# A change to a kernel

A Trainium2 kernel in raw Bass. Each change is traced through the code before it is run; then its result is given, and at the end why.

## The inputs

From the reference program:

~~~python
kernel_name = 'mk_perceiver_d1_seqx_r8_d2a0ea'
~~~

The reference program's inputs, by name, type and shape:

~~~text
x: float32 [128, 32, 128]
ctx_768: float32 [128, 257, 96]
L0_xattn_Wq: float32 [128, 1024]
L0_xattn_Wk: float32 [96, 1024]
L0_xattn_Wv: float32 [96, 1024]
L0_xattn_Wo: float32 [1024, 128]
L0_xattn_bo: float32 [128]
L0_attn_mix_k: float32 [1, 1, 128]
L0_attn_mix_v: float32 [1, 1, 128]
L0_attn_mix_r: float32 [1, 1, 128]
L0_attn_W_key: float32 [128, 128]
L0_attn_W_value: float32 [128, 128]
L0_attn_W_receptance: float32 [128, 128]
L0_attn_W_output: float32 [128, 128]
L0_attn_time_decay: float32 [16]
L0_attn_time_first: float32 [16]
L0_ffn_Wr: float32 [8, 128]
L0_ffn_br: float32 [8]
L0_ffn_W1: float32 [8, 512, 128]
L0_ffn_b1: float32 [8, 512]
L0_ffn_W2: float32 [8, 128, 512]
L0_ffn_b2: float32 [8, 128]
~~~

## The kernel

This version passes the check below. Parts that the changes do not touch are left out, as marked.

~~~python
from contextlib import ExitStack
import concourse.bass as bass
from concourse import mybir
ALU = mybir.AluOpType
ACT = mybir.ActivationFunctionType
AX = mybir.AxisListType
F32 = mybir.dt.float32
F16 = mybir.dt.float16
I32 = mybir.dt.int32
U32 = mybir.dt.uint32
P = 128
EPS = 1e-5
FMAX = 3.4028234663852886e38
def wait(eng, sem, value):
    if isinstance(value, int) and value <= 0:
        return
    eng.wait_ge(sem, value)
class Chain:
    def __init__(self, eng, sem):
        self.eng, self.sem, self.base, self.count = eng, sem, 0, 0
    def at(self, base):
        self.base, self.count = base, 0
    def link(self, ins):
        self.count += 1
        ins.then_inc(self.sem, 1)
        self.eng.wait_ge(self.sem, self.base + self.count)
    def mark(self, ins):
        self.count += 1
        ins.then_inc(self.sem, 1)
def perceiver_layer_kernel(nc, x, ctx, ctxT, WqT, WkT, WvT, Wo, bo, mixT, W4T, WrT, br, W1T, b1T_d, W2T, b2, out):
    B, N, C = x.shape
    _, M, CC = ctx.shape
    HD = WqT.shape[0]
    H = 16
    D = HD // H
    SCALE = float(D) ** -0.5
    TOK = B * N
    G = TOK // P
    GB = P // N
    QT = H * N // P
    Q = H * N
    MC = M // P
    LAST = M - 1
    assert M == MC * P + 1 and Q == 512
    NP2 = 2
    CH = 8
    CT = G // CH
    SEQ = CT * GB
    T = CT * P
    E = WrT.shape[1]
    FF = W1T.shape[2]
    FC = FF // P
    HS = C // H
    R3 = 3
    MG = 2
    MS = MG * GB
    MT = MG * P
    MCH = G // MG
    LR = R3 * QT
    RW = C + 3
    NT = G + E
    UN = 4
    PK = 8
    NK = NT // PK
    FAR = 1 << 20
    top = ExitStack()
    def sb(name, shape, dt=F32):
        return top.enter_context(nc.sbuf_tensor(name, shape, dt))
    def sem(name):
        return top.enter_context(nc.semaphore(name))
    with top:
        bank = [top.enter_context(nc.psum_tensor(f"bank{i}", [P, 512], F32)) for i in range(8)]
        R = sb("R", [P, G, RW])
        X = R[:, :, 0:C]
        identf = sb("identf", [P, P])
# ... lines 76 to 92 left out
        NQ = 4
        GQ = G // NQ
# ... lines 95 to 161 left out
        s_cTh = sem("s_cTh")
        s_z = [sem(f"s_z{i}") for i in range(NP2)]
        s_cT = sem("s_cT")
        s_q = sem("s_q")
        s_qh = sem("s_qh")
        s_ql = sem("s_ql")
        s_S = sem("s_S")
        s_nmax = sem("s_nmax")
        s_exp = sem("s_exp")
        s_rs = sem("s_rs")
        s_pn = sem("s_pn")
        s_ehi = sem("s_ehi")
        s_elo = sem("s_elo")
        s_left = sem("s_left")
        s_L12 = sem("s_L12")
        s_T = sem("s_T")
        s_Th = sem("s_Th")
        s_Tl = sem("s_Tl")
        s_PV = sem("s_PV")
        s_Oh = sem("s_Oh")
        s_Ol = sem("s_Ol")
        s_y = sem("s_y")
        s_res = sem("s_res")
        s_w2 = sem("s_w2")
        s_tab = sem("s_tab")
        s_texp = sem("s_texp")
        s_tdve = sem("s_tdve")
        s_m = {n: sem("m_" + n) for n in ("w", "zero", "stat", "mv", "rs", "rs2", "xd", "xn", "xT", "xc", "k", "v", "r", "ek", "er", "er1", "sum",
                                          "esum", "dx", "mdx", "xm", "ekv", "fab", "cs", "st", "scl", "sst", "dn", "num", "dm",
                                          "rec", "o", "y", "res", "stat3")}
        s_w3 = sem("s_w3")
        s_w3r = [sem(f"s_w3r{h}") for h in range(4)]
        s_w3h = sem("s_w3h")
# ... lines 195 to 207 left out
        s_store = [sem(f"s_store{u}") for u in range(4)]
        s_t = {n: sem("t_" + n) for n in ("xn", "xT", "xh", "xl", "h", "hr", "hh", "hl", "y", "yb", "out")}
        block = top.enter_context(nc.Block())
        arena = ExitStack()
        def asb(name, shape, dt=F32):
            return arena.enter_context(nc.sbuf_tensor(name, shape, dt))
        x1h = asb("x1h", [P, TOK], F16)
        x1l = asb("x1l", [P, TOK], F16)
        bob = asb("bob", [P, C])
        Ahi = asb("Ahi", [P, H, CC], F16)
        Alo = asb("Alo", [P, H, CC], F16)
        Bhi = asb("Bhi", [CC, H, C], F16)
        Blo = asb("Blo", [CC, H, C], F16)
        raw = asb("raw", [P, NP2, GB, MC, CC])
        NC8 = NP2 * GB
        chi = asb("chi", [P, NC8, MC, CC], F16)
        clo = asb("clo", [P, NC8, MC, CC], F16)
        c256 = asb("c256", [P, CC])
        c256h = asb("c256h", [P, CC], F16)
        c256l = asb("c256l", [P, CC], F16)
        rawT = asb("rawT", [CC, NP2, GB, M])
        Z = asb("Z", [P, NP2, GB, QT, CC], F16)
        MP = M + 1
        cT = asb("cT", [CC, 4, 2, MP], F16)
        qh = asb("qh", [CC, NP2, GB, Q], F16)
        ql = asb("ql", [CC, NP2, GB, Q], F16)
        nmax = asb("nmax", [P, NP2, QT])
        sums = asb("sums", [P, NP2, QT])
        rsum = asb("rsum", [P, NP2, QT])
        Pe = asb("Pe", [P, NP2, QT, M])
        Pn = asb("Pn", [P, NP2, QT, M])
        e12p = asb("e12p", [P, NP2, P], F16)
        Th = asb("Th", [P, NP2, MC, Q], F16)
        Tl = asb("Tl", [P, NP2, MC, Q], F16)
        L12 = asb("L12", [P, NP2, P], F16)
        Oh = asb("Oh", [CC, NP2, H, P], F16)
        Ol = asb("Ol", [CC, NP2, H, P], F16)
        warena = ExitStack()
        wqT = warena.enter_context(nc.sbuf_tensor("wqT", [P, H // 2, P], F32))
        wkT = warena.enter_context(nc.sbuf_tensor("wkT", [P, H // 2, CC], F32))
        wvT = warena.enter_context(nc.sbuf_tensor("wvT", [P, H // 2, CC], F32))
        wo_r = warena.enter_context(nc.sbuf_tensor("wo_r", [P, H // 2, C], F32))
        warena.close()
        arena.close()
        late = ExitStack()
        def lsb(name, shape, dt=F32):
            return late.enter_context(nc.sbuf_tensor(name, shape, dt))
        w1r = lsb("w1r", [P, E, FF])
        w2fr = lsb("w2fr", [P, E, FF])
# ... lines 257 to 279 left out
        before = lsb("before", [P, G, E])
# ... lines 281 to 297 left out
        hh = lsb("hh", [P, UN, FC, P], F16)
        hl = lsb("hl", [P, UN, FC, P], F16)
        yb = lsb("yb", [P, UN, C + 1])
        yout = lsb("yout", [P, UN, C])
# ... lines 302 to 304 left out
        zdram = nc.dram_tensor("last_rows", [R3, B, CC], F16, kind="Internal").ap()
        SB = (0, 1, 2, 0)
        xt_dram = x.rearrange("(g b) n c -> (b n) g c", b=GB)
        out_rows = out.rearrange("b n c -> (b n) c")
        sorted_rows = nc.dram_tensor("sorted_rows", [NT * P, RW], F32, kind="Internal").ap()
        ctx_main = ctx[:, 0:MC * P, :].rearrange("b (p s) c -> p b s c", s=MC)
        def heads(buf, k):
            return buf[:, :, :].rearrange("p (q two) c -> p two q c", two=2)[:, k % 2, 4 * (k // 2):4 * (k // 2) + 4, :]
        def where(it, j):
            return 8 * it + j, 2 * it + j // GB, j % GB, (j // GB) % NP2
        def pe_scores(n, par, b, s4, tiles):
            wait(nc.tensor, s_cTh, n + 1)
            wait(nc.tensor, s_cT, n + 1)
            for t in tiles:
                wait(nc.tensor, s_exp, QT * n + 1 if t == 3 else QT * (n - 1) + (t or 3) + 1)
                for k, (w, c) in enumerate(((qh, 0), (qh, 1), (ql, 0))):
                    last = nc.tensor.matmul(bank[SB[t]][:, 0:M], w[:, par, b, t * P:(t + 1) * P],
                                            cT[:, s4, c, 0:M], start=(k == 0), stop=(k == 2))
                last.then_inc(s_S, 1)
        QB = (0, 1, 2, 3)
        def pe_q(k, c, tok, b=3, free=None):
            wait(nc.tensor, s_ql, k if free is None else free)
            for hh in range(QT):
                h = QT * c + hh
                for k, (w, a) in enumerate(((Ahi, x1h), (Ahi, x1l), (Alo, x1h))):
                    last = nc.tensor.matmul(bank[b][0:CC, hh * P:(hh + 1) * P], w[:, h, :], a[:, tok],
                                            start=(k == 0), stop=(k == 2))
            last.then_inc(s_q, 1)
        def pe_pv(n, par, s8, gp, b, pairs):
            wait(nc.tensor, s_Ol, n)
            k = 0
            for w, p, s in ((chi, Th, s_Th), (clo, Th, None), (chi, Tl, s_Tl)):
                for c in range(MC):
                    if s is not None:
                        wait(nc.tensor, s, MC * n + c + 1)
                    nc.tensor.matmul(bank[6][0:CC, :], w[:, s8, c, :], p[:, par, c, :], start=(k == 0), stop=False)
                    k += 1
            wait(nc.tensor, s_L12, n + 1)
            if b == 0:
                wait(nc.tensor, s_z[gp], 16 * QT * pairs)
            for t in range(QT):
                last = nc.tensor.matmul(bank[6][0:CC, t * P:(t + 1) * P], Z[:, gp, b, t, :], L12[:, par, :],
                                        start=False, stop=(t == QT - 1))
            last.then_inc(s_PV, 1)
        def pe_y(n, part, par):
            wait(nc.tensor, s_res, n - 5)
            if n_static(n) == 5:
                wait(nc.tensor, s_abl, 8)
            for h in range(part * QT, part * QT + QT):
                for k, (o, w) in enumerate(((Oh, Bhi), (Oh, Blo), (Ol, Bhi))):
                    last = nc.tensor.matmul(bank[7][:, 512 - C:512], o[:, par, h, :], w[:, h, :],
                                            start=(h == part * QT and k == 0), stop=(h == part * QT + QT - 1 and k == 2))
            last.then_inc(s_y, 1)
        def pe_probsT(n, par, c):
            wait(nc.tensor, s_Tl, MC * (n - 1) + c + 1)
            for t in range(QT):
                last = nc.tensor.transpose(bank[4 + c][:, t * P:(t + 1) * P], Pn[:, par, t, c * P:(c + 1) * P],
                                           identf[:, :])
            last.then_inc(s_T, 1)
        def n_static(n):
            return n if isinstance(n, int) else None
        def exists(n, last=B):
            return not isinstance(n, int) or 0 <= n < last
        def pe_step(it, j):
            n, g, jj, gp = where(it, j)
            if exists(n + 1):
                if (j + 1) % GB == 0:
                    wait(nc.tensor, s_ql, n + 5)
                pe_scores(n + 1, ((j + 1) // GB) % NP2, (j + 1) % GB, (j + 1) % 4, (0, 1, 2))
            if exists(n + 5):
                pe_mix_free(it, j)
                pe_q(n + 5, (j + 1) % GB, bass.ds(P * (g + 1 + (jj + 1) // GB), P))
            if exists(n + 1):
                pe_scores(n + 1, ((j + 1) // GB) % NP2, (j + 1) % GB, (j + 1) % 4, (3,))
            if exists(n - 1):
                pe_pv(n - 1, (j - 1) % NP2, (j - 1) % NC8, ((j - 1) // GB) % NP2, (j - 1) % GB,
                      it + 1 + (j - 1) // NC8)
            if exists(n - 5):
                if jj == 1:
                    wait(nc.tensor, s_Ol, GB * g)
                wait(nc.tensor, s_L12, n if n_static(n) is None else min(n, B))
                pe_y(n, (jj + 3) % GB, gp if jj == 0 else 1 - gp)
            if exists(n):
                wait(nc.tensor, s_elo, n + 1)
                wait(nc.tensor, s_L12, n)
                nc.tensor.transpose(bankh[7][:, 0:P], e12p[:, n_par(j), :], ident[:, :]).then_inc(s_left, 1)
                wait(nc.tensor, s_pn, n + 1)
                pe_probsT(n, n_par(j), 0)
            pe_mix(it, j, n)
            pe_early(n)
            if exists(n):
                pe_probsT(n, n_par(j), 1)
        def chunk(it, back):
            c = it - back
            return c if exists(c, MCH) else None
        UNIT = {4: 1, 6: 2, 8: 3, 10: 4, 12: 5, 14: 6, 20: 7}
        def pe_early(n):
            n = n_static(n)
            if n is not None and -1 <= n < 3:
                k = n + 1
                wait(nc.tensor, s_ql, n + 6)
                wait(nc.tensor, s_wvo, 32)
                for a in range(4):
                    lo, pair = (k % 2) * D, k // 2 * 4 + a
                    last = nc.tensor.matmul(bank[3][0:CC, a * C:(a + 1) * C], wvT[lo:lo + D, pair, :],
                                            wo_r[lo:lo + D, pair, :], start=True, stop=True)
                last.then_inc(s_ab, 1)
            if n in UNIT:
                wait(nc.tensor, s_ql, n + 6)
                wait(nc.tensor, s_xn1, UNIT[n] + 1)
                pe_norm_T(UNIT[n] % 2, 3, s_x1T)
        def act_early(n):
            n = n_static(n)
            if n is not None and -1 <= n < 3:
                k = n + 1
                wait(nc.scalar, s_ab, 5 + k)
                nc.scalar.activation(heads(Bhi, k), bank[3][0:CC, :].rearrange("p (a c) -> p a c", a=4), ACT.Copy)\
                    .then_inc(s_abh, 1)
            if n in UNIT:
# ... lines 424 to 432 left out
        def act_x1h(u):
            wait(nc.scalar, s_x1T, u + 1)
            nc.scalar.activation(x1h[:, T * u:T * (u + 1)], bank[3][:, :], ACT.Copy).then_inc(s_x1h, 1)
        def dve_x1l(u):
            wait(nc.vector, s_x1h, u + 1)
            nc.vector.tensor_tensor(x1l[:, T * u:T * (u + 1)], bank[3][:, :], x1h[:, T * u:T * (u + 1)],
                                    ALU.subtract).then_inc(s_x1l, 1)
        def dve_moments1(groups):
            for k in groups:
                if k % GQ == 0:
                    nc.vector.wait_ge(s_x[k // GQ], 16)
                nc.vector.bn_stats(stats[:, k, :], X[:, k, :]).then_inc(s_ln, 1)
            for k in groups:
                nc.vector.wait_ge(s_ln, k + 1)
                nc.vector.bn_aggr(mv1[:, k, :], stats[:, k, :]).then_inc(s_mv1, 1)
        def dve_norm1(u):
            wait(nc.vector, s_x1T, u - 1)
            wait(nc.vector, s_rst1, u // 2 + 1)
            for t in range(CT):
                k = CT * u + t
                last = nc.vector.tensor_scalar(xn[:, u % 2, t, :], X[:, k, :], mv1[:, k, 0:1], rst1[:, k:k + 1],
                                               ALU.subtract, ALU.mult)
            last.then_inc(s_xn1, 1)
# ... lines 456 to 482 left out
        def dve_early_end(n):
            n = n_static(n)
            if n is not None and -1 <= n < 3:
                k = n + 1
                wait(nc.vector, s_abh, 5 + k)
                nc.vector.tensor_tensor(heads(Blo, k), bank[3][0:CC, :].rearrange("p (a c) -> p a c", a=4),
                                        heads(Bhi, k), ALU.subtract).then_inc(s_abl, 1)
            if n in UNIT:
                dve_x1l(UNIT[n])
# ... lines 492 to 509 left out
        def pool_bo(u):
            wait(nc.gpsimd, s_bob, 16)
            wait(nc.gpsimd, s_xn1, u + 1)
            xc = X[:, CT * u:CT * (u + 1), :]
            nc.gpsimd.tensor_tensor(xc, xc, bob[:, :].unsqueeze(1).broadcast_to([P, CT, C]), ALU.add).then_inc(s_bo, 1)
        def pool_early(n):
            n = n_static(n)
            if n in (2, 6, 10):
                pool_rstd1({2: 1, 6: 2, 10: 3}[n])
            if n in UNIT:
                pool_bo(UNIT[n])
            if n == 3:
                pool_tables()
        def pool_tables():
            nc.gpsimd.iota(tt[:, :], pattern=[[1, N + 1]], base=0, channel_multiplier=0,
                           allow_small_or_imprecise_dtypes=True).then_inc(s_tab, 1)
            nc.gpsimd.memset(onesn[:, :], 1.0).then_inc(s_tab, 1)
            nc.gpsimd.memset(blk[:, :], 1.0).then_inc(s_tab, 1)
# ... lines 528 to 557 left out
        def pe_mix_bank(it, j, n):
            if exists(n + 5):
                wait(nc.tensor, s_ql, n + 6)
            else:
                wait(nc.tensor, s_ql, B)
                pe_mix_free(it, j)
        def pe_mix(it, j, n):
            if j == -1 and chunk(it, 2) is not None:
                c = it - 2
                pe_mix_bank(it, j, n)
                wait(nc.tensor, s_m["xn"], c + 1)
                for t in range(MG):
                    last = nc.tensor.transpose(bank[3][:, t * P:(t + 1) * P], xn2[:, t, :], identf[:, :])
                last.then_inc(s_m["xT"], 1)
            if j == 0 and chunk(it, 2) is not None:
                c = it - 2
                pe_mix_bank(it, j, n)
                wait(nc.tensor, s_m["xc"], c + 1)
                if n_static(it) == 2:
                    wait(nc.tensor, s_m["w"], 2)
                    wait(nc.tensor, s_tab, 5)
                    wait(nc.tensor, s_w2, 32)
                nc.tensor.matmul(bank[3][:, 0:MT], wka[:, :], xT33[:, :, 1:N + 1], start=True, stop=False)
                nc.tensor.matmul(bank[3][:, 0:MT], wkb[:, :], xT33[:, :, 0:N], start=False, stop=True)\
                    .then_inc(s_m["k"], 1)
            if j == 5 and chunk(it, 3) is not None:
                c = it - 3
                pe_mix_bank(it, j, n)
                wait(nc.tensor, s_m["o"], c + 1)
                for t in range(MG):
                    last = nc.tensor.matmul(bank[3][:, t * P:(t + 1) * P], oT[:, t * P:(t + 1) * P],
                                            w2T[:, 3, :], start=True, stop=True)
                last.then_inc(s_m["y"], 1)
            if j == 1 and chunk(it, 2) is not None:
                c = it - 2
                pe_mix_bank(it, j, n)
                wait(nc.tensor, s_m["ek"], c + 1)
                nc.tensor.matmul(bank[3][:, 0:MT], blk[:, :], ek[:, :], start=True, stop=True).then_inc(s_m["sum"], 1)
            if j == 2 and chunk(it, 2) is not None:
                c = it - 2
                pe_mix_bank(it, j, n)
                wait(nc.tensor, s_m["xm"], c + 1)
                nc.tensor.matmul(bank[3][:, 0:MT], w2T[:, 1, :], xm[:, 0, :], start=True, stop=True).then_inc(s_m["v"], 1)
            if j == 3 and chunk(it, 2) is not None:
                c = it - 2
                pe_mix_bank(it, j, n)
                wait(nc.tensor, s_m["xm"], c + 1)
                nc.tensor.matmul(bank[3][:, 0:MT], w2T[:, 2, :], xm[:, 1, :], start=True, stop=True).then_inc(s_m["r"], 1)
        def n_par(j):
            return j % NP2
        def act_step(it, j):
            n, g, jj, gp = where(it, j)
            if exists(n - 1):
                wait(nc.scalar, s_PV, n - 2)
                for c in range(MC):
                    wait(nc.scalar, s_T, MC * (n - 1) + c + 1)
                    nc.scalar.activation(Th[:, n_par(j - 1), c, :], bank[4 + c][:, :], ACT.Copy).then_inc(s_Th, 1)
            for t in range(QT):
                if t == 2 and exists(n + 4):
                    if (j + 4) % GB == 0:
                        wait(nc.scalar, s_ctxT[((j + 4) // GB) % NP2],
                             16 * (it + 1 + ((j + 4) // GB - ((j + 4) // GB) % NP2) // NP2))
                    act_cT(n + 4, (j + 4) % 4, ((j + 4) // GB) % NP2, (j + 4) % GB)
                if exists(n + 1):
                    if t == 0:
                        wait(nc.scalar, s_elo, n)
                    wait(nc.scalar, s_nmax, QT * (n + 1) + t + 1)
                    nc.scalar.activation(Pe[:, n_par(j + 1), t, :], bank[SB[t]][:, 0:M], ACT.Exp,
                                         bias=nmax[:, n_par(j + 1), t:t + 1],
                                         accum_out=sums[:, n_par(j + 1), t:t + 1]).then_inc(s_exp, 1)
                if t == 2 and exists(n + 5):
                    act_q(n + 5, (gp + 1 + (jj + 1) // GB) % NP2, (j + 1) % GB)
            if exists(n - 1):
                if (j - 1) % GB == 0:
                    wait(nc.scalar, s_y, GB * (g - 1))
                wait(nc.scalar, s_PV, n)
                nc.scalar.activation(Oh[:, ((j - 1) // GB) % NP2, :, ((j - 1) % GB) * N:((j - 1) % GB + 1) * N],
                                     bank[6][0:CC, :].rearrange("p (h t) -> p h t", h=H), ACT.Copy).then_inc(s_Oh, 1)
            act_mix(it, j)
            act_early(n)
        def act_cT(n, s4, par, b):
            wait(nc.scalar, s_S, QT * (n - 3))
            nc.scalar.activation(cT[:, s4, 0, 0:M], rawT[:, par, b, :], ACT.Copy).then_inc(s_cTh, 1)
        def act_mix(it, j):
            if j == -1 and chunk(it, 2) is not None:
# ... lines 643 to 645 left out
                wait(nc.scalar, s_m["xT"], c + 1)
                nc.scalar.activation(xT33[:, :, 1:N + 1], time(bank[3][:, 0:MT]), ACT.Copy).then_inc(s_m["xc"], 1)
            if j == 0 and chunk(it, 2) is not None:
                c = it - 2
# ... lines 650 to 652 left out
            if j == 1 and chunk(it, 2) is not None:
# ... lines 654 to 656 left out
                wait(nc.scalar, s_m["sum"], c + 1)
                nc.scalar.activation(esum[:, :], bank[3][:, 0:MT], ACT.Copy).then_inc(s_m["esum"], 1)
            if j == 3 and chunk(it, 2) is not None:
                c = it - 2
# ... lines 661 to 664 left out
                wait(nc.scalar, s_m["er"], c + 1)
                nc.scalar.activation(er1[:, :], er[:, :], ACT.Copy, bias=1.0).then_inc(s_m["er1"], 1)
        def q_view(buf, par, c):
            return buf[:, par, :, c * P:(c + 1) * P].rearrange("p b (h t) -> p h b t", h=QT)
        def act_q(k, par, c, b=3):
            wait(nc.scalar, s_q, k + 1)
            wait(nc.scalar, s_S, QT * (k - c) - QT * GB)
            nc.scalar.activation(q_view(qh, par, c), bank[b][0:CC, :].rearrange("p (h b t) -> p h b t", h=QT, b=GB),
                                 ACT.Copy).then_inc(s_qh, 1)
        def dve_q(k, par, c, b=3):
            wait(nc.vector, s_qh, k + 1)
            nc.vector.tensor_tensor(q_view(ql, par, c), bank[b][0:CC, :].rearrange("p (h b t) -> p h b t", h=QT, b=GB),
                                    q_view(qh, par, c), ALU.subtract).then_inc(s_ql, 1)
        def dve_step(it, j):
            n, g, jj, gp = where(it, j)
            for kind, t in (("max", 0), ("max", 1), ("low", 0), ("max", 2), ("low", 1), ("max", 3)):
                if kind == "low" and exists(n - 1):
                    wait(nc.vector, s_Th, MC * (n - 1) + t + 1)
                    nc.vector.tensor_tensor(Tl[:, n_par(j - 1), t, :], bank[4 + t][:, :], Th[:, n_par(j - 1), t, :],
                                            ALU.subtract).then_inc(s_Tl, 1)
                if t == 3:
                    dve_stat_waits(it, j, n, g, jj)
                if kind == "max" and exists(n + 1):
                    wait(nc.vector, s_S, QT * (n + 1) + t + 1)
                    nc.vector.tensor_reduce(nmax[:, n_par(j + 1), t:t + 1], bank[SB[t]][:, 0:M], AX.X, ALU.max,
                                            negate=True).then_inc(s_nmax, 1)
            dve_stat(it, j, g, jj, gp)
            dve_mix_a(it, j)
            if jj == 1 and exists(g - 2, G):
                wait(nc.vector, s_m["stat"], g - 1)
            if exists(n + 5):
                dve_q(n + 5, (gp + 1 + (jj + 1) // GB) % NP2, (j + 1) % GB)
            if jj == 1 and exists(g - 2, G):
                nc.vector.bn_aggr(mv[:, gp, :], stats2[:, gp, :]).then_inc(s_m["mv"], 1)
            dve_mix_b(it, j)
            dve_early(n)
            if exists(n + 1):
                wait(nc.vector, s_exp, QT * (n + 2))
                wait(nc.vector, s_pn, n)
                nc.vector.reciprocal(rsum[:, n_par(j + 1), :], sums[:, n_par(j + 1), :]).then_inc(s_rs, 1)
            dve_mix_c(it, j)
            if exists(n):
                wait(nc.vector, s_left, n + 1)
                wait(nc.vector, s_PV, n - 1)
                nc.vector.tensor_copy(L12[:, n_par(j), :], bankh[7][:, 0:P]).then_inc(s_L12, 1)
            if exists(n - 5):
                wait(nc.vector, s_y, n - 4)
                tile = X[:, bass.ds(g - (2 if jj == 0 else 1), 1), :].rearrange("p o c -> p (o c)")
                nc.vector.tensor_tensor(tile, tile, bank[7][:, 512 - C:512], ALU.add).then_inc(s_res, 1)
            if exists(n - 1):
                wait(nc.vector, s_Oh, n)
                sl = (slice(None), ((j - 1) // GB) % NP2, slice(None), slice(((j - 1) % GB) * N, ((j - 1) % GB + 1) * N))
                nc.vector.tensor_tensor(Ol[sl], bank[6][0:CC, :].rearrange("p (h t) -> p h t", h=H), Oh[sl],
                                        ALU.subtract).then_inc(s_Ol, 1)
            dve_mix_end(it, j)
            dve_early_end(n)
        def dve_stat_waits(it, j, n, g, jj):
            if jj == 1 and exists(g - 2, G):
                wait(nc.vector, s_res, GB * (g - 1))
                wait(nc.vector, s_m["mv"], g - 3)
                wait(nc.vector, s_m["xd"], it - 1)
            if j == 6 and chunk(it, 3) is not None:
                wait(nc.vector, s_m["res"], it - 2)
        def dve_stat(it, j, g, jj, gp):
            if jj == 1 and exists(g - 2, G):
                nc.vector.bn_stats(stats2[:, gp, :],
                                   X[:, bass.ds(g - 2, 1), :].rearrange("p o c -> p (o c)")).then_inc(s_m["stat"], 1)
            if j == 6 and chunk(it, 3) is not None:
                c = it - 3
                for t in range(MG):
                    nc.vector.bn_stats(stats[:, bass.ds(MG * c + t, 1), :].rearrange("p o s -> p (o s)"),
                                       X[:, bass.ds(MG * c + t, 1), :].rearrange("p o c -> p (o c)")).then_inc(s_m["stat3"], 1)
        def dve_scans(c, k, half):
            wait(nc.vector, s_m["st"], 2 * c - 1 + k)
            wait(nc.vector, s_m["fab"], 2 * c + 1 + k)
            for b in range(half * MS // 2, (half + 1) * MS // 2):
                last = nc.vector.tensor_tensor_scan(cs[:, 1 - k, b, 1:N + 1], onesn[:, :],
                                                    fab[:, 1 - k, b * N:(b + 1) * N], 0.0, ALU.mult, ALU.add)
            last.then_inc(s_m["cs"], 1)
        def dve_state(c, k):
            wait(nc.vector, s_m["sst"], 2 * c)
            wait(nc.vector, s_m["st"], 2 * c + 1 + k)
            nc.vector.tensor_scalar(scl[:, 1 - k, :], sraw[:, 1 - k, :], -FMAX, FMAX, ALU.max, ALU.min)\
                .then_inc(s_m["scl"], 1)
            wait(nc.vector, s_m["scl"], 2 * c + 1 + k)
            nc.vector.scalar_tensor_tensor(sst[:, 1 - k, :], sraw[:, 1 - k, :], FMAX, scl[:, 1 - k, :],
                                           ALU.is_le, ALU.mult).then_inc(s_m["sst"], 1)
        def dve_mix_a(it, j):
            if j in (3, 4) and chunk(it, 2) is not None:
                dve_scans(it - 2, j - 3, 0)
            if j in (5, 6) and chunk(it, 2) is not None:
                dve_state(it - 2, j - 5)
            if j == -1 and chunk(it, 3) is not None:
                c = it - 3
                wait(nc.vector, s_m["dm"], c)
                wait(nc.vector, s_m["esum"], c + 1)
                wait(nc.vector, s_m["sst"], 2 * c + 1)
                nc.vector.scalar_tensor_tensor(den[:, :], esum[:, :], nlw[:, 1:2], sst[:, 1, :], ALU.mult, ALU.add)\
                    .then_inc(s_m["dn"], 1)
# ... lines 764 to 777 left out
        def dve_mix_c(it, j):
            if j == 0 and chunk(it, 3) is not None:
                c = it - 3
                wait(nc.vector, s_m["o"], c)
                wait(nc.vector, s_m["dm"], c + 1)
                nc.vector.reciprocal(rec[:, :], denm[:, :]).then_inc(s_m["rec"], 1)
        def dve_mix_end(it, j):
# ... lines 785 to 790 left out
            if j == 2 and chunk(it, 2) is not None:
# ... lines 792 to 796 left out
                nc.vector.tensor_tensor(ekv[:, :], ek[:, :], bank[3][:, 0:MT], ALU.mult).then_inc(s_m["ekv"], 1)
        def pool_prep(n, s8, par, b):
            wait(nc.gpsimd, s_PV, n - 7)
            nc.gpsimd.tensor_tensor(chi[:, s8, :, :], raw[:, par, b, :, :],
                                    one[:, 0:1].unsqueeze(2).broadcast_to([P, MC, CC]), ALU.mult)\
                .then_inc(s_chi, 1)
            wait(nc.gpsimd, s_chi, n + 1)
            nc.gpsimd.tensor_tensor(clo[:, s8, :, :], raw[:, par, b, :, :], chi[:, s8, :, :], ALU.subtract)\
                .then_inc(s_clo, 1)
        def pool_cT(n, s4, par, b):
            wait(nc.gpsimd, s_cTh, n + 1)
            nc.gpsimd.tensor_tensor(cT[:, s4, 1, 0:M], rawT[:, par, b, :], cT[:, s4, 0, 0:M], ALU.subtract)\
                .then_inc(s_cT, 1)
        def pool_step(it, j):
            n, g, jj, gp = where(it, j)
            if exists(n + 1):
                wait(nc.gpsimd, s_rs, n + 2)
                wait(nc.gpsimd, s_T, MC * n)
                par = n_par(j + 1)
                nc.gpsimd.tensor_tensor(Pn[:, par, :, :], Pe[:, par, :, :],
                                        rsum[:, par, :].unsqueeze(2).broadcast_to([P, QT, M]), ALU.mult)\
                    .then_inc(s_pn, 1)
                wait(nc.gpsimd, s_pn, n + 2)
                wait(nc.gpsimd, s_left, n)
                lastcol = Pn[:, par, :, LAST:M].rearrange("p t o -> p (t o)")
                e12 = e12p[:, par, 0:LR].rearrange("p (r t) -> p r t", t=QT)
                nc.gpsimd.tensor_tensor(e12[:, 0:R3:2, :], lastcol.unsqueeze(1).broadcast_to([P, 2, QT]),
                                        one[:, 0:1].unsqueeze(2).broadcast_to([P, 2, QT]), ALU.mult).then_inc(s_ehi, 1)
                wait(nc.gpsimd, s_ehi, n + 2)
                nc.gpsimd.tensor_tensor(e12[:, 1, :], lastcol, e12[:, 0, :], ALU.subtract).then_inc(s_elo, 1)
            if exists(n + 4):
                if (j + 4) % GB == 0:
                    wait(nc.gpsimd, s_ctx[((j + 4) // GB) % NP2], 16 * (it + 1 + ((j + 4) // GB - ((j + 4) // GB) % NP2) // NP2))
                pool_prep(n + 4, (j + 4) % NC8, ((j + 4) // GB) % NP2, (j + 4) % GB)
                if (j + 4) % GB == 0:
                    wait(nc.gpsimd, s_ctxT[((j + 4) // GB) % NP2],
# ... lines 833 to 836 left out
        def pool_mix(it, j):
# ... lines 838 to 855 left out
            if j == 6 and chunk(it, 1) is not None:
                c = it - 1
                nc.gpsimd.tensor_tensor(xd[:, :, :], X[:, bass.ds(MG * c, MG), :],
                                        mv[:, :, 0:1].broadcast_to([P, MG, C]), ALU.subtract).then_inc(s_m["xd"], 1)
                wait(nc.gpsimd, s_m["rs2"], c + 1)
                wait(nc.gpsimd, s_m["xd"], c + 1)
# ... lines 862 to 902 left out
        LIT = B // 8
        def pipeline(eng, step):
            for i in range(4):
                for j in range(-1, 7):
                    step(i, j)
            with eng.Fori(4, LIT - 1) as it:
                for j in range(-1, 7):
                    step(it, j)
            for j in range(-1, 7):
                step(LIT - 1, j)
            for j in range(-1, 5):
                step(LIT, j)
        def drain_mix(step):
            for j in range(5, 7):
                step(LIT, j)
            for j in range(-1, 7):
                step(LIT + 1, j)
            for j in range(-1, 7):
                step(LIT + 2, j)
        def time(a):
            return a.rearrange("p (s n) -> p s n", n=N)
        def over_seqs(a):
            return a.unsqueeze(1).broadcast_to([P, MS, N])
        def over_tiles(eng, step, routed=True):
            packs, experts = {}, {}
            def expert(s):
                q, digit = divmod(s, PK)
                if q not in packs:
                    packs[q] = eng.value_load(pk[0:1, q:q + 1], min_val=0, max_val=E ** PK - 1)
                if s not in experts:
                    experts[s] = (packs[q] // E ** digit) % E
                return experts[s]
            for it in range(NT // UN + 2):
                for u in range(1 - UN, 1):
                    step(it, u, lambda v: expert(UN * it + v))
        def dve_var(chain):
            chain.mark(nc.vector.tensor_tensor(tmpv[:, :], stats[:, :, 1], stats[:, :, 4], ALU.add))
            chain.mark(nc.vector.tensor_tensor(std[:, :], stats[:, :, 1], stats[:, :, 4], ALU.subtract))
            chain.link(nc.vector.tensor_tensor(rst[:, :], stats[:, :, 2], stats[:, :, 5], ALU.add))
            chain.mark(nc.vector.tensor_scalar(mean[:, :], tmpv[:, :], 0.5, None, ALU.mult))
            chain.link(nc.vector.scalar_tensor_tensor(varp[:, :], std[:, :], 0.25, std[:, :], ALU.mult, ALU.mult))
            chain.link(nc.vector.tensor_scalar(tmpv[:, :], rst[:, :], 1.0 / C, EPS, ALU.mult, ALU.add))
        def dve_rstd(chain):
            nc.vector.tensor_tensor(varp[:, :], varp[:, :], tmpv[:, :], ALU.add).then_inc(s_var, 1)
            nc.vector.wait_ge(s_var, 1)
            nc.vector.wait_ge(s_std, 1)
            chain.link(nc.vector.reciprocal(rst[:, :], std[:, :]))
            chain.link(nc.vector.tensor_tensor(tmpv[:, :], rst[:, :], rst[:, :], ALU.mult))
            chain.link(nc.vector.tensor_tensor(tmpv[:, :], tmpv[:, :], varp[:, :], ALU.mult))
            chain.link(nc.vector.tensor_scalar(tmpv[:, :], tmpv[:, :], -0.5, 1.5, ALU.mult, ALU.add))
            chain.link(nc.vector.tensor_tensor(rst[:, :], rst[:, :], tmpv[:, :], ALU.mult))
        def act_std():
            nc.scalar.wait_ge(s_var, 1)
            nc.scalar.activation(std[:, :], varp[:, :], ACT.Sqrt).then_inc(s_std, 1)
        def dve_norm(i, par, s):
            for t in range(CT):
                k = CT * i + t
                last = nc.vector.tensor_scalar(xn[:, par, t, :], X[:, bass.ds(k, 1), :].rearrange("p o c -> p (o c)"),
                                               mean[:, bass.ds(k, 1)],
                                               rst[:, bass.ds(k, 1)], ALU.subtract, ALU.mult)
            last.then_inc(s, 1)
        def pe_norm_T(par, b, s):
            for t in range(CT):
                last = nc.tensor.transpose(bank[b][:, t * P:(t + 1) * P], xn[:, par, t, :], identf[:, :])
            last.then_inc(s, 1)
        @block.sync
        def _(sp):
            GX = G // NQ
            def load_x(i):
                sp.dma_start(X[:, GX * i:GX * (i + 1), :], xt_dram[:, GX * i:GX * (i + 1), :]).then_inc(s_x[i], 16)
            def load_ctx(g, par):
                b0 = GB * g
                wait(sp, s_clo, GB * (g - 1))
                wait(sp, s_cT, GB * (g - 1))
                sp.dma_start(rawT[:, par, :, :], ctxT[bass.ds(b0, GB), :, :].rearrange("b c m -> c b m"))\
                    .then_inc(s_ctxT[par], 16)
                sp.dma_start(raw[:, par, :, 0:MC, :], ctx_main[:, bass.ds(b0, GB), :, :]).then_inc(s_ctx[par], 16)
            def load_z(g, par):
                wait(sp, s_PV, GB * (g - 1))
                for t in range(QT):
                    sp.dma_start(Z[t:LR:QT, par, :, t, :], zdram[:, bass.ds(GB * g, GB), :]).then_inc(s_z[par], 16)
# ... lines 984 to 986 left out
            sp.dma_start(c256[:, :], ctx[:, LAST, :]).then_inc(s_c256, 16)
            load_ctx(0, 0)
            load_ctx(1, 1)
            sp.dma_start(bob[:, :], bo.rearrange("(o c) -> o c", o=1).broadcast_to([P, C])).then_inc(s_bob, 16)
            sp.dma_start(wvT[:, :, :], WvT.rearrange("(a p) c -> p a c", p=P)).then_inc(s_wvo, 16)
            sp.dma_start(wo_r[:, :, :], Wo.rearrange("(a p) c -> p a c", p=P)).then_inc(s_wvo, 16)
            sp.wait_ge(s_ch, 2)
            for r, part in enumerate((c256h, c256h, c256l)):
                sp.dma_start(zdram[r], part[:, :]).then_inc(s_zd, 16)
            for i in range(1, NQ):
                load_x(i)
            sp.dma_start(w2T[:, :, :], W4T).then_inc(s_w2, 16)
            sp.dma_start(mix[:, :], mixT).then_inc(s_w2, 16)
            sp.wait_ge(s_zd, 16 * R3)
            sp.wait_ge(s_raw0, 2)
            load_z(0, 0)
            load_z(1, 1)
            with sp.Fori(1, G // 2) as i:
                for par in range(NP2):
                    load_ctx(2 * i + par, par)
                    load_z(2 * i + par, par)
            sp.wait_ge(s_res, GB * G)
            sp.dma_start(wrT[:, :], WrT).then_inc(s_small, 16)
            sp.dma_start(b1T[:, :], b1T_d).then_inc(s_small, 16)
            sp.dma_start(brb[:, :], br.rearrange("(o e) -> o e", o=1).broadcast_to([P, E])).then_inc(s_w3, 16)
            sp.dma_start(b2b[:, :, 0:C], b2.rearrange("(o e) d -> o e d", o=1).broadcast_to([P, E, C])).then_inc(s_w3, 16)
            sp.wait_ge(s_ftab, 8)
            sp.dma_start(sorted_rows.rearrange("(t p) c -> p t c", p=P),
                         fill[:, :].unsqueeze(1).broadcast_to([P, NT, RW])).then_inc(s_fill, 16)
            for h in range(4):
                e2 = slice(E // 4 * h, E // 4 * (h + 1))
                sp.dma_start(w1r[:, e2, :], W1T[:, e2, :]).then_inc(s_w3r[h], 16)
                sp.dma_start(w2fr[:, e2, :], W2T[:, e2, :]).then_inc(s_w3r[h], 16)
            sp.wait_ge(s_sorted, 16 * G)
            def load_tile(s, u):
                wait(sp, s_t["xn"], s - UN + 1)
                wait(sp, s_t["yb"], s - UN + 1)
                sp.dma_start(xs[:, u, :], sorted_rows[bass.ds(P * s, P), :]).then_inc(s_xs[u], 16)
            for u in range(UN):
                load_tile(u, u)
            with sp.Fori(1, NT // UN) as i:
                for u in range(UN):
                    load_tile(UN * i + u, u)
# ... lines 1030 to 1032 left out
        def _(pool):
            nc.gpsimd.memset(identf[:, :], 0.0).then_inc(s_id, 1)
            nc.gpsimd.memset(one[:, :], 1.0).then_inc(s_id, 1)
            pool.wait_ge(s_id, 2)
            nc.gpsimd.affine_select(out=identf[:, :], in_=identf[:, :], compare_op=ALU.not_equal, fill=1.0,
                                    base=0, pattern=[[-1, P]], channel_multiplier=1).then_inc(s_const, 1)
            for i, value in enumerate((EPS, -0.5, 1.5)):
                nc.gpsimd.memset(consts[:, i, :], value).then_inc(s_m["zero"], 1)
            pool.wait_ge(s_const, 1)
            nc.gpsimd.tensor_copy(ident[:, :], identf[:, :]).then_inc(s_const, 1)
            nc.gpsimd.memset(e12p[:, :, :], 0.0).then_inc(s_raw0, 1)
            pool.wait_ge(s_m["zero"], 3)
# ... lines 1045 to 1048 left out
            pool.wait_ge(s_ch, 1)
            nc.gpsimd.tensor_tensor(c256l[:, :], c256[:, :], c256h[:, :], ALU.subtract).then_inc(s_ch, 1)
            nc.gpsimd.memset(Z[:, :, :, :, :], 0.0).then_inc(s_raw0, 1)
            for b in range(GB - 1):
# ... lines 1053 to 1060 left out
            nc.gpsimd.iota(desc[:, :], pattern=[[-1, E]], base=E, channel_multiplier=0,
                           allow_small_or_imprecise_dtypes=True).then_inc(s_m["zero"], 1)
            nc.gpsimd.memset(tri[:, :], 1.0).then_inc(s_ftab, 1)
            nc.gpsimd.memset(onesh[:, :], 1.0).then_inc(s_ftab, 1)
# ... lines 1065 to 1067 left out
            nc.gpsimd.iota(kk[:, :, :], pattern=[[0, E], [P, G]], base=0, channel_multiplier=0,
                           allow_small_or_imprecise_dtypes=True).then_inc(s_ftab, 1)
            nc.gpsimd.iota(ti[:, :, :], pattern=[[1, NT], [0, E]], base=0, channel_multiplier=0,
                           allow_small_or_imprecise_dtypes=True).then_inc(s_ftab, 1)
            pool.wait_ge(s_ftab, 7)
            nc.gpsimd.iota(fill[:, C:C + 1], pattern=[[1, 1]], base=FAR, channel_multiplier=1,
                           allow_small_or_imprecise_dtypes=True).then_inc(s_ftab, 1)
            nc.gpsimd.iota(R[:, :, C], pattern=[[P, G]], base=0, channel_multiplier=1,
                           allow_small_or_imprecise_dtypes=True).then_inc(s_ftab, 1)
            pool.wait_ge(s_ftab, 9)
            nc.gpsimd.affine_select(out=tri[:, :], in_=tri[:, :], compare_op=ALU.is_gt, fill=0.0, base=0,
# ... lines 1079 to 1106 left out
        def _(act):
# ... lines 1108 to 1120 left out
            for i in range(CH):
                act.wait_ge(s_f["xT"], i + 1)
                wait(act, s_f["rt"], i - 1)
                nc.scalar.activation(x3T[:, i % 2, :], bank[4 * (i % 2)][:, :], ACT.Copy).then_inc(s_f["xc"], 1)
            for k in range(2 * E):
                dst, src = ((W1h, w1r), (W2h, w2fr))[k % 2]
                act.wait_ge(s_w3r[k // 4], 32)
                nc.scalar.activation(dst[:, k // 2, :], src[:, k // 2, :], ACT.Copy).then_inc(s_w3h, 1)
            act.wait_ge(s_te, 1)
            act.wait_ge(s_f["lg"], CH)
            def act_tile(it, u, expert):
                s = UN * it + u
                if exists(s, NT):
                    v = u % 2
                    e = expert(u)
                    wait(act, s_t["hl"], s - 1)
                    wait(act, s_t["h"], s + 1)
                    act.wait_ge(s_small, 32)
# ... lines 1139 to 1142 left out
                if exists(s + 2, NT):
                    wait(act, s_t["h"], s + 1)
                    wait(act, s_t["xT"], s + 3)
                    nc.scalar.activation(xsh[:, u % 2, :], bank[u % 2][:, 0:P], ACT.Copy).then_inc(s_t["xh"], 1)
                if exists(s, NT):
                    wait(act, s_t["y"], s - 3)
                    wait(act, s_t["hr"], s + 1)
                    nc.scalar.activation(hh[:, u % UN, :, :], hr[:, u % 2, :, :], ACT.Copy).then_inc(s_t["hh"], 1)
            over_tiles(act, act_tile)
        def pe_warm(count):
            for _ in range(count):
                nc.tensor.matmul(bank[2][:, 0:P], identf[:, :], identf[:, :], start=True, stop=True)
        @block.tensor
        def _(pe):
# ... lines 1157 to 1191 left out
            for k, m in enumerate((tri, onesh)):
                nc.tensor.matmul(bank[2 + k][:, 0:G * E], m[:, :], hot[:, :, :].rearrange("p g e -> p (g e)"),
                                 start=True, stop=True).then_inc(s_cnt, 1)
            pe.wait_ge(s_f["lg"], CH)
            pe.wait_ge(s_te, 1)
            def pe_tile(it, u, expert):
# ... lines 1198 to 1210 left out
                if exists(s + 2, NT):
                    wait(pe, s_t["xn"], s + 3)
                    wait(pe, s_t["xl"], s + 1)
                    nc.tensor.transpose(bank[v][:, 0:P], xsn[:, v, :], identf[:, :]).then_inc(s_t["xT"], 1)
                if exists(s - 2, NT):
                    e = expert(u - 2)
                    wait(pe, s_t["hl"], s - 1)
                    wait(pe, s_t["out"], s - 3)
                    pe.wait_ge(s_w3l, 2 * E)
# ... lines 1220 to 1227 left out
        def _(dve):
            dve_moments1(range(GQ))
            for k in range(4):
                dve.wait_ge(s_abh, k + 1)
                nc.vector.scalar_tensor_tensor(heads(Alo, k), bank[4 + k][:, 0:4 * CC].rearrange("p (a c) -> p a c", a=4),
                                               SCALE, heads(Ahi, k), ALU.mult, ALU.subtract).then_inc(s_abl, 1)
                if k == 0:
                    dve_norm1(0)
# ... lines 1236 to 1303 left out
            def dve_tile(it, u, expert):
# ... lines 1305 to 1311 left out
                if exists(s + 3, NT):
# ... lines 1313 to 1315 left out
                    nc.vector.tensor_scalar(xsn[:, v, :], xs[:, w, 0:C], xs[:, w, C + 1:C + 2], xs[:, w, C + 2:C + 3],
                                            ALU.subtract, ALU.mult).then_inc(s_t["xn"], 1)
                if exists(s, NT):
                    wait(dve, s_t["y"], s - 3)
                    wait(dve, s_t["hh"], s + 1)
                    nc.vector.tensor_tensor(hl[:, u % UN, :, :], hr[:, u % 2, :, :], hh[:, u % UN, :, :], ALU.subtract)\
                        .then_inc(s_t["hl"], 1)
                if exists(s - 2, NT):
                    v, w = u % 2, (u - 2) % UN
# ... lines 1325 to 1331 left out
_OUTS = [((128, 32, 128), 'float32')]
def kernel(**inputs):
# ... lines 1334 to 1339 left out
    B, M, CC = ctx.shape
    C = given['x'].shape[2]
    main = ctx[:, :M - 1].reshape(B, (M - 1) // 2, 2, CC).transpose(0, 3, 2, 1).reshape(B, CC, M - 1)
    w1, w2 = given['L0_ffn_W1'], given['L0_ffn_W2']
    E, FF, _ = w1.shape
    FC = FF // C
# ... lines 1346 to 1358 left out
    for i, a in enumerate(laid):
        a = _np.ascontiguousarray(a)
        arrays[f"in_{i}_dram"] = a
        args.append(nc.dram_tensor(f"in_{i}_dram", a.shape, _mybir.dt.from_np(a.dtype), kind="ExternalInput").ap())
    for i, (shape, dtype) in enumerate(_OUTS):
        dt = _mybir.dt.from_np(_np.dtype(dtype))
        args.append(nc.dram_tensor(f"out_{i}_dram", shape, dt, kind="ExternalOutput").ap())
# ... lines 1366 to 1369 left out
~~~

## The check

Each version is built for the chip and then run in the instruction-level simulator with its race detector on. The run must end, and the outputs must be finite and agree with the reference within bounds. A version can fail by a data race, a semaphore race, a deadlock, NaN or inf, wrong values, a read of memory that it has not written, or a refusal by the build. The simulator fills memory that was never written with NaN and refuses most reads of bytes that still belong to an earlier tile. The race detector takes semaphore waits and drains, with what follows from them, as order. Queue order serves between TensorE's matmuls and transposes, except in the row-tile case below; on another engine it does not order a compute instruction's write after an earlier compute instruction's read, whatever the distance. It also counts as data races, when nothing orders them, two engines on one PSUM bank and 32-partition quadrant, reads included; two matmuls from different row tiles of one tiling mode into one bank and quadrant; and two Pool instructions in which different Q7 cores both read or both write the same 16 partitions, the cores being counted from each operand's start partition. A wait on an engine's compute instruction covers its earlier compute instructions. Most reads of SBUF or PSUM bytes last written under another tensor's name are refused, padding included.

## Change 1, to the kernel above

~~~diff
--- before.py
+++ after.py
@@ -175,8 +175,9 @@
         s_left = sem("s_left")
         s_L12 = sem("s_L12")
         s_T = sem("s_T")
-        s_Th = sem("s_Th")
-        s_Tl = sem("s_Tl")
+        s_go = sem("s_go")
+        s_Ph = sem("s_Ph")
+        s_Pl = sem("s_Pl")
         s_PV = sem("s_PV")
         s_Oh = sem("s_Oh")
         s_Ol = sem("s_Ol")
@@ -237,8 +238,8 @@
         Pe = asb("Pe", [P, NP2, QT, M])
         Pn = asb("Pn", [P, NP2, QT, M])
         e12p = asb("e12p", [P, NP2, P], F16)
-        Th = asb("Th", [P, NP2, MC, Q], F16)
-        Tl = asb("Tl", [P, NP2, MC, Q], F16)
+        PHL = asb("PHL", [P, NP2, 2, 2, 2, MC * P], F16)
+        PT = asb("PT", [P, NP2, 2, 2 * 2 * MC, P], F16)
         L12 = asb("L12", [P, NP2, P], F16)
         Oh = asb("Oh", [CC, NP2, H, P], F16)
         Ol = asb("Ol", [CC, NP2, H, P], F16)
@@ -333,11 +334,11 @@
         def pe_pv(n, par, s8, gp, b, pairs):
             wait(nc.tensor, s_Ol, n)
             k = 0
-            for w, p, s in ((chi, Th, s_Th), (clo, Th, None), (chi, Tl, s_Tl)):
+            wait(nc.tensor, s_T, 32 * (n + 1))
+            for w, hl in ((chi, 0), (clo, 0), (chi, 1)):
                 for c in range(MC):
-                    if s is not None:
-                        wait(nc.tensor, s, MC * n + c + 1)
-                    nc.tensor.matmul(bank[6][0:CC, :], w[:, s8, c, :], p[:, par, c, :], start=(k == 0), stop=False)
+                    p = PT[:, par, :, :, :].rearrange("p h (l t c) r -> p h l t c r", l=2, t=2)
+                    nc.tensor.matmul(bank[6][0:CC, :], w[:, s8, c, :], p[:, :, hl, :, c, :], start=(k == 0), stop=False)
                     k += 1
             wait(nc.tensor, s_L12, n + 1)
             if b == 0:
@@ -355,12 +356,6 @@
                     last = nc.tensor.matmul(bank[7][:, 512 - C:512], o[:, par, h, :], w[:, h, :],
                                             start=(h == part * QT and k == 0), stop=(h == part * QT + QT - 1 and k == 2))
             last.then_inc(s_y, 1)
-        def pe_probsT(n, par, c):
-            wait(nc.tensor, s_Tl, MC * (n - 1) + c + 1)
-            for t in range(QT):
-                last = nc.tensor.transpose(bank[4 + c][:, t * P:(t + 1) * P], Pn[:, par, t, c * P:(c + 1) * P],
-                                           identf[:, :])
-            last.then_inc(s_T, 1)
         def n_static(n):
             return n if isinstance(n, int) else None
         def exists(n, last=B):
@@ -388,12 +383,8 @@
                 wait(nc.tensor, s_elo, n + 1)
                 wait(nc.tensor, s_L12, n)
                 nc.tensor.transpose(bankh[7][:, 0:P], e12p[:, n_par(j), :], ident[:, :]).then_inc(s_left, 1)
-                wait(nc.tensor, s_pn, n + 1)
-                pe_probsT(n, n_par(j), 0)
             pe_mix(it, j, n)
             pe_early(n)
-            if exists(n):
-                pe_probsT(n, n_par(j), 1)
         def chunk(it, back):
             c = it - back
             return c if exists(c, MCH) else None
@@ -607,11 +598,12 @@
             return j % NP2
         def act_step(it, j):
             n, g, jj, gp = where(it, j)
-            if exists(n - 1):
-                wait(nc.scalar, s_PV, n - 2)
-                for c in range(MC):
-                    wait(nc.scalar, s_T, MC * (n - 1) + c + 1)
-                    nc.scalar.activation(Th[:, n_par(j - 1), c, :], bank[4 + c][:, :], ACT.Copy).then_inc(s_Th, 1)
+            if exists(n):
+                wait(nc.scalar, s_T, 32 * (n - 1))
+                wait(nc.scalar, s_pn, n + 1)
+                for h in range(2):
+                    nc.scalar.activation(PHL[:, n_par(j), h, 0, :, :], Pn[:, n_par(j), 2 * h:2 * h + 2, 0:MC * P], ACT.Copy)\
+                        .then_inc(s_Ph, 1)
             for t in range(QT):
                 if t == 2 and exists(n + 4):
                     if (j + 4) % GB == 0:
@@ -678,10 +670,10 @@
         def dve_step(it, j):
             n, g, jj, gp = where(it, j)
             for kind, t in (("max", 0), ("max", 1), ("low", 0), ("max", 2), ("low", 1), ("max", 3)):
-                if kind == "low" and exists(n - 1):
-                    wait(nc.vector, s_Th, MC * (n - 1) + t + 1)
-                    nc.vector.tensor_tensor(Tl[:, n_par(j - 1), t, :], bank[4 + t][:, :], Th[:, n_par(j - 1), t, :],
-                                            ALU.subtract).then_inc(s_Tl, 1)
+                if kind == "low" and exists(n):
+                    wait(nc.vector, s_Ph, 2 * n + t + 1)
+                    nc.vector.tensor_tensor(PHL[:, n_par(j), t, 1, :, :], Pn[:, n_par(j), 2 * t:2 * t + 2, 0:MC * P],
+                                            PHL[:, n_par(j), t, 0, :, :], ALU.subtract).then_inc(s_Pl, 1)
                 if t == 3:
                     dve_stat_waits(it, j, n, g, jj)
                 if kind == "max" and exists(n + 1):
@@ -811,7 +803,7 @@
             n, g, jj, gp = where(it, j)
             if exists(n + 1):
                 wait(nc.gpsimd, s_rs, n + 2)
-                wait(nc.gpsimd, s_T, MC * n)
+                wait(nc.gpsimd, s_Pl, 2 * n)
                 par = n_par(j + 1)
                 nc.gpsimd.tensor_tensor(Pn[:, par, :, :], Pe[:, par, :, :],
                                         rsum[:, par, :].unsqueeze(2).broadcast_to([P, QT, M]), ALU.mult)\
@@ -1001,10 +993,20 @@
             sp.wait_ge(s_raw0, 2)
             load_z(0, 0)
             load_z(1, 1)
-            with sp.Fori(1, G // 2) as i:
-                for par in range(NP2):
-                    load_ctx(2 * i + par, par)
-                    load_z(2 * i + par, par)
+            def sp_step(it, j):
+                n, g, jj, gp = where(it, j)
+                if exists(n):
+                    wait(sp, s_PV, n - 1)
+                    for h in range(2):
+                        wait(sp, s_Pl, 2 * n + h + 1)
+                        sp.sem_inc(s_go)
+                        sp.dma_start(PT[:, n_par(j), h, :, :], PHL[:, n_par(j), h, :, :, :], transpose=True)\
+                            .then_inc(s_T, 16)
+                if jj == 0 and exists(g + 2, G) and (n_static(n) is None or g >= 0):
+                    load_ctx(g + 2, gp)
+                if jj == 1 and exists(g + 1, G) and (n_static(n) is None or g >= 1):
+                    load_z(g + 1, 1 - gp)
+            pipeline(sp, sp_step)
             sp.wait_ge(s_res, GB * G)
             sp.dma_start(wrT[:, :], WrT).then_inc(s_small, 16)
             sp.dma_start(b1T[:, :], b1T_d).then_inc(s_small, 16)
~~~

### Trace

1. The hunks in order.
 - Semaphores: s_Th and s_Tl go; s_go, s_Ph and s_Pl come; s_T stays with a new producer.
 - Buffers: Th and Tl (4096 B each per partition) go. PHL and PT (8192 B each) come, both with two parity slots.
 - pe_pv: one wait on s_T for 32*(n+1), and the moving operand becomes a PT view.
 - pe_probsT and its two calls go, with the PE waits on s_Tl and s_pn. Banks 4 and 5 lose that use.
 - act_step: the Th copies out of banks 4 and 5 become two fp16 casts of Pn into PHL, after s_T 32*(n-1) and s_pn n+1.
 - dve_step: "low" writes the fp16 remainder into PHL.
 - pool_step: the Pn guard moves from s_T to s_Pl 2*n.
 - SP: the load loop becomes pipeline(sp, sp_step), with two transposing DMAs per n, each adding 16 to s_T, and loads placed at jj 0 and 1.

2. Layout. The source `PHL[:, n_par(j), h, :, :, :]` is [128, l=2, t=2, 256], so 1024 contiguous fp16 per partition. Its 128-column block index is l*4 + t*2 + c, with c in 0..1. PT has 2*2*MC = 8 blocks of [P, 128], and pe_pv splits them as "(l t c)". For hl=0, c=1 it takes blocks 1 and 3 for both h, giving columns h, t, r: 2*2*128 = 512 in query order. This equals the old t*P order, and block c of the tokens meets `w[:, s8, c, :]`. The indices close.

3. Legality. The Trainium skill's DMA page asks of a transposing DMA an SP or ACT issuer, a 2-byte dtype, an SBUF destination and a partition dim that is a multiple of 16. Here they are SP, F16, PT and 128. Offsets are multiples of 2048 B within the tensors. All transposes in the printed lines come from SP, so there is one transposing stream. Whether the builder accepts 4-D in against 3-D out is not shown; the element counts agree at 1024 per partition.

4. Space. Net growth is 8192 B in the arena. Several top and late tensors are left out, so the total cannot be formed.

5. Does Pool overwrite Pn while it is still read? Pn(n+1) uses the slot of Pn(n-1). Its readers are the ACT cast and the DVE remainder of n-1, and `wait(nc.gpsimd, s_Pl, 2 * n)` covers both remainders, each of which followed its cast through s_Ph. Pool's own reads of the last column precede s_elo n, which exp(n+1) waits for before s_rs n+2. Closed.

6. Is chi still ordered before the PV matmul, now that s_Th and s_pn are gone from PE? chi(n) and clo(n) are earlier Pool instructions than Pn(n). ACT waits s_pn n+1, DVE waits s_Ph, SP waits s_Pl, and PE waits s_T. The chain carries the order. Closed, provided the s_T wait means what it says.

7. SP loop trips. For it=0, j=-1, n=-1 and nothing is issued. At j=0, n=0: transposes, then load_ctx(2, 0). At j=1, g=0 and load_z is skipped, since z(1) was preloaded. At j=4, g=1: load_ctx(3, 1). At j=5: load_z(2, 0) after s_PV 4. A middle trip it=5, j=0: n=40, g=10, load_ctx(12, 0); Pool needs it at n=44. Last: it=15, j=0 has g=30, so load_ctx(32) is refused, and j=1 loads z(31). At it=16, j=-1 gives n=127; later n do not exist. Every load is kept once.

8. Deadlock? DMA n needs Pl(n) and s_PV n-1, that is PV(n-2). PV(n-2) needs DMA n-2. Ph(n) needs s_T 32*(n-1), DMA n-2, and Pn(n), made in Pool step n-1 from the reciprocal of DVE step n-1. The edges point backwards, and load_ctx(g+2) at step 4g precedes its use at 4g+4. No cycle in the printed lines.

9. PT reuse: DMA n writes the slot that PV(n-2) read, and `wait(sp, s_PV, n - 1)` is met after PV(n-2). PHL reuse: cast n overwrites the source of DMA n-2, guarded only by s_T 32*(n-1). Both this and pe_pv depend on whose increments make up s_T.

10. Can increments of a later DMA meet these waits? Take n=10. PV(10) waits s_T 352, the total of DMAs 0 to 10. DMA 11 is issued after s_PV 10, which is PV(9), and PV(9) waited s_T 320, DMAs 0 to 9. It also needs Pl 23 and 24, which follow Ph(11); that cast waited s_T 320 as well. None of these waits requires DMA 10 to have finished.

11. Does another path force DMA 10 to finish before DMA 11 is issued? Only a wait on s_T 352, or on PV(10), could. Ph(11) comes at the start of ACT step 11; ACT step 10 waited for s_PV 10, PV(9), and then in act_early for s_x1T from PE step 10, also before pe_pv(10). DVE "low" 0 in step 11 follows max 0 and 1 of n=12, whose scores come at the head of PE step 11, before pe_pv(10). DVE step 10 ended on Ol(9) and then, in dve_early_end, on x1l, whose s_x1h comes from ACT step 10. "low" 1 follows max 2, also before pe_pv(10). Pool's Pn(11) waits s_Pl 20 and s_rs 12. So no path contains PV(10). `sp.sem_inc(s_go)` is waited on by nothing printed and only counts on SP.

12. So DMAs 10 and 11 can be in flight together, four transfers adding to one s_T. PE waits for 352 and ACT, at cast 12, also waits for 352, while increments of DMA 11 may arrive from 320 upward. The skill's DMA page says that completion is not FIFO per issuing engine, and that two DMAs in flight on one semaphore can fill the count early; it asks for one semaphore per in-flight slot. The same SP queue thus gives no order. The passing loads follow that form: s_ctx, s_ctxT and s_z are split by parity.

13. The two transposes within one n share s_T harmlessly by themselves, since every wait is for a multiple of 32 covering both. The fault is only across n and n+1. If 352 were met early, PV could also read PT(10) during its write, and cast 12 could overwrite PHL under DMA 10; these data races follow from the same wait.

14. Weighing. Layout, loop coverage, Pn reuse and the wait graph close. What remains is s_T: a wait for 32*(n+1) that the increments of DMA n or of DMA n+1 can meet, with nothing ordering the second after the first. The forecast is a semaphore race on s_T. The counterweight is a detector that would take same-queue transposes as completing in order, in which case the change would pass.

Verdict before the run: it fails with a semaphore race (chance of passing: 34 in 100).

### Result

The version failed with a semaphore race.

~~~text
SemaphoreRace: PE (I-5853) waits for semaphore $150 s_T >= 32, which can be met by SP (I-84) (incremented it to 16), SP (I-87) (incremented it to 32) and also by SP (I-87) (incremented it to 32), SP (I-94) (incremented it to 48): on hardware the wait may pass after either.
~~~

## Trying a fix

Steps 10 to 12 found this fault. PE's s_T >= 32 for n=0 should count SP I-84 and I-87, but I-94, the first transpose of n=1, can supply 16 instead. ACT's s_T wait has the same slip. Each parity slot needs its own semaphore and totals.

~~~diff
--- before.py
+++ after.py
@@ -175,5 +175,5 @@
         s_left = sem("s_left")
         s_L12 = sem("s_L12")
-        s_T = sem("s_T")
+        s_T = [sem(f"s_T{i}") for i in range(NP2)]
         s_go = sem("s_go")
         s_Ph = sem("s_Ph")
@@ -335,5 +335,5 @@
             wait(nc.tensor, s_Ol, n)
             k = 0
-            wait(nc.tensor, s_T, 32 * (n + 1))
+            wait(nc.tensor, s_T[par], 16 * (n - par + 2))
             for w, hl in ((chi, 0), (clo, 0), (chi, 1)):
                 for c in range(MC):
@@ -600,5 +600,5 @@
             n, g, jj, gp = where(it, j)
             if exists(n):
-                wait(nc.scalar, s_T, 32 * (n - 1))
+                wait(nc.scalar, s_T[n_par(j)], 16 * (n - n_par(j)))
                 wait(nc.scalar, s_pn, n + 1)
                 for h in range(2):
@@ -1002,5 +1002,5 @@
                         sp.sem_inc(s_go)
                         sp.dma_start(PT[:, n_par(j), h, :, :], PHL[:, n_par(j), h, :, :, :], transpose=True)\
-                            .then_inc(s_T, 16)
+                            .then_inc(s_T[n_par(j)], 16)
                 if jj == 0 and exists(g + 2, G) and (n_static(n) is None or g >= 0):
                     load_ctx(g + 2, gp)
~~~

PV(0) and PV(1) each wait for 32 on their own semaphore; casts 2 and 3 wait for the same totals. DMA n+2 is issued after s_PV n+1 and after Ph(n+2), so its increments follow both waits on DMA n. The formulas stay linear in the loop variable. One more semaphore is taken. Remaining risks are a left-out use of s_T, a hidden data race in the arena, or a transposed layout that differs from the PT view. Chance of passing: 77 in 100.

The patched version passed the check.

The run confirms the split by parity, and with it the halved totals, the transposed layout and the space; the patched version was not run on a chip. The patch cures the fault: DMA n+2 is ordered after the waits on DMA n. It adds no wait and keeps DMA n and n+1 free to overlap, with the two halves of one n sharing a semaphore. It gives up nothing but one more semaphore.

## Why change 1 failed

For a wait for at least a count, an increment that it does not count is safe when ordered after the wait, or after the increments that the wait counted; here the next n's transposes were ordered after neither. The Trainium skill's DMA page gives the base: completion is not FIFO per issuing engine, and each in-flight slot needs its own semaphore. Before the change, `s_T` was incremented by TensorE transposes in program order.

On a chip. A chip could be harmed too: that page reports stale data read when two in-flight DMAs shared a semaphore. This kernel on a chip: not run.

The trace in hindsight. Steps 10 to 12 decided it and hold. The trace worked the case at n=10; the message reports the first one, n=0, where `wait(sp, s_PV, n - 1)` and cast 1's wait have values of 0 or less and are skipped.

The result settles the doubt in step 14: the detector does not take same-queue transposes as completing in order. The build's acceptance of the 4-D to 3-D transpose, left open in step 3, is settled as well, since the run started and the patched version passes with those operands. The space total left open in step 4 also fits. Step 13's reading of the two halves of one n is borne out: they still share a semaphore in the patched version.

To carry over. When a producer moves from TensorE to DMAs, list every DMA that can be in flight when a cumulative wait is made; if one that the wait does not count is ordered neither after the wait nor after the counted ones' completion, give it another semaphore, one per in-flight slot, or add a wait that puts it in one of those orders.
